# A change to a kernel

A Trainium2 kernel in Tile. Each change is traced through the code before it is run; then its result is given, and at the end why.

## The inputs

The reference program's inputs, by name, type and shape:

~~~text
x: float32 [4, 512, 512]
ctx_2048: float32 [4, 512, 512]
g_xattn: float32 [2]
g_ffn: float32 [2]
L0_xattn_w: float32 [512]
L0_xattn_u: float32 [512]
L0_ffn_w1: float32 [2048, 512]
L0_ffn_w2: float32 [2048, 512]
L0_ffn_w3: float32 [512, 2048]
L1_xattn_wq: float32 [512, 512]
L1_xattn_bq: float32 [512]
L1_xattn_wkv: float32 [1024, 512]
L1_xattn_bkv: float32 [1024]
L1_xattn_wp: float32 [512, 512]
L1_xattn_bp: float32 [512]
L1_ffn_gamma: float32 [512]
L1_ffn_W: float32 [512, 512]
~~~

## The kernel

This version passes the check below. Parts that the changes do not touch are left out, as marked.

~~~python
import math
from itertools import groupby
from contextlib import ExitStack
import concourse.bass as bass
import concourse.tile as tile
from concourse import mybir
from concourse.masks import make_identity
from concourse._compat import with_exitstack
F32 = mybir.dt.float32
F32R = mybir.dt.float32r
BF16 = mybir.dt.bfloat16
I8 = mybir.dt.int8
I32 = mybir.dt.int32
AF = mybir.ActivationFunctionType
ALU = mybir.AluOpType
AX = mybir.AxisListType
PSUM = bass.MemoryType.PSUM
DRAM = bass.MemoryType.DRAM
P = 128
MAGIC = 12582912.0
LN_EPS = 1e-5
RMS_EPS = 1e-6
NEG_INF = -1e38
# ... lines 24 to 45 left out
):
    nc = tc.nc
    NB, T, D = x.shape
    FF = w1.shape[0]
    NT, NC, NF = T // P, D // P, FF // D
    NH, DH = 16, 32
    NP = NH // 2
    QSCALE = 1.0 / math.sqrt(DH)
    GS = 64
    ROWS = 3
    NG = D // GS
    cp = ctx.enter_context(tc.tile_pool(name="const", bufs=1))
    st = ctx.enter_context(tc.tile_pool(name="state", bufs=4))
    sm = ctx.enter_context(tc.tile_pool(name="small", bufs=4))
    ring = ctx.enter_context(tc.tile_pool(name="ring", bufs=5))
    ff = ctx.enter_context(tc.tile_pool(name="ffn", bufs=2))
    wk = ctx.enter_context(tc.tile_pool(name="wkv", bufs=1))
    psum = {}
    dr = ctx.enter_context(tc.tile_pool(name="scratch", bufs=1, space=DRAM))
    ident = cp.tile([P, P], F32, name="ident")
    make_identity(nc, ident)
    identb = cp.tile([P, P], BF16, name="identb")
    nc.vector.tensor_copy(identb, ident)
    ones = cp.tile([P, P], F32, name="ones")
    nc.gpsimd.memset(ones, 1.0)
    comb = cp.tile([P, 2, DH], F32, name="comb")
# ... lines 72 to 78 left out
    magic = cp.tile([P, 2], F32, name="magic")
    nc.gpsimd.memset(magic[:, 0:1], MAGIC)
    nc.gpsimd.memset(magic[:, 1:2], -MAGIC)
    wqT = cp.tile([P, NC, D], BF16, name="wqT")
    wpT = cp.tile([P, NC, D], BF16, name="wpT")
    wfT = cp.tile([P, NC, D], BF16, name="wfT")
    gates = cp.tile([P, 4], F32, name="gates")
    wc = cp.tile([P, NC], F32, name="wc")
    uc = cp.tile([P, NC], F32, name="uc")
    wcn = cp.tile([P, NC], F32, name="wcn")
    ucn = cp.tile([P, NC], F32, name="ucn")
    bqc = cp.tile([P, NC], F32, name="bqc")
    bp_b = cp.tile([P, D], F32, name="bp_b")
    gamma_b = cp.tile([P, D], F32, name="gamma_b")
    sq = cp.tile([P, NC], F32, name="sq")
    swp_b = cp.tile([P, D], F32, name="swp_b")
    coef = cp.tile([P, 4], F32, name="coef")
    wD = [[dr.tile([P, NC, D], F32, name=f"wD{m}_{f}") for f in range(NF)] for m in range(3)]
    cD = [dr.tile([P, NC, T], F32, name=f"cD{b}") for b in range(NB)]
    kD = [[dr.tile([2, P, T], F32, name=f"kD{b}_{g}") for g in range(NC)] for b in range(NB)]
    vD = [dr.tile([P, NT, D], F32, name=f"vD{b}") for b in range(NB)]
    qD = [[dr.tile([2, P, T], F32, name=f"qD{b}_{g}") for g in range(NC)] for b in range(NB)]
    def psum_tile(name, tag, dtype=F32):
        pool, bufs = psum["now"]
        return pool.tile([P, D], dtype, name=name, tag=tag, bufs=bufs[tag])
    def bank(name, dtype=F32):
        return psum_tile(name, "m", dtype)
    def behind(ins, other):
        tc.add_manual_dep(
            ins.ins,
            other.ins.name,
            mybir.DependencyInfo(
                mybir.DependencyClass.NoSync, mybir.DependencyReason.DATA
            ),
        )
    turn = {"on": True}
    def in_turn(ins):
        if "on" in turn:
            if "ahead" in turn:
                behind(ins, turn["ahead"])
            turn["last"] = ins
        return ins
    def next_turn():
        if "last" in turn:
            turn["ahead"] = turn["last"]
    def matmul(*args, **kwargs):
        return in_turn(nc.tensor.matmul(*args, **kwargs))
    def transpose(*args):
        return in_turn(nc.tensor.transpose(*args))
    def blocks(a):
        return a.rearrange("p (c q) -> p c q", q=P)
    def bcast(row):
        return row.unsqueeze(0).to_broadcast([P, row.shape[0]])
    def columns(row):
        return row.rearrange("(c p) -> p c", p=P)
    def rsqrt(v, n):
        half = sm.tile([P, n], I32, name="rs_half", tag="rs_half")
        nc.vector.tensor_scalar(half, v.bitcast(I32), 1, None, ALU.logical_shift_right)
        y = sm.tile([P, n], F32, name="rs_y", tag="rs_y")
# ... lines 138 to 140 left out
        for _ in range(3):
            t = sm.tile([P, n], F32, name="rs_t", tag="rs_t")
            nc.vector.scalar_tensor_tensor(t, y, -0.5, v, ALU.mult, ALU.mult)
            nc.vector.tensor_tensor(t, t, y, ALU.mult)
            y2 = sm.tile([P, n], F32, name="rs_y", tag="rs_y")
# ... lines 146 to 148 left out
    def rsqrt_aside(v, n):
        half = sm.tile([P, n], I32, name="rs_half", tag="rs_half")
        nc.vector.tensor_scalar(half, v.bitcast(I32), 1, None, ALU.logical_shift_right)
        y = sm.tile([P, n], F32, name="rs_y", tag="rs_y")
# ... lines 153 to 155 left out
        for _ in range(3):
            t = sm.tile([P, n], F32, name="rs_t", tag="rs_t")
# ... lines 158 to 160 left out
            y2 = sm.tile([P, n], F32, name="rs_y", tag="rs_y")
# ... lines 162 to 164 left out
    def layernorm(xb, rms=False, tiles=range(NT), pinned=False):
        n = len(tiles)
        mv = sm.tile([P, n, 2], F32, name="mv", tag="mv")
        for i, t in enumerate(tiles):
            s6 = sm.tile([P, 6], F32, name="s6", tag="s6")
# ... lines 170 to 173 left out
        v = sm.tile([P, n], F32, name="ln_v", tag="ln_v")
# ... lines 175 to 180 left out
        r = sm.tile([P, 2, n], F32, name="ln_r", tag="ln_r", bufs=6)
# ... lines 182 to 184 left out
    def centred(dst, xb, r, t):
        nc.scalar.activation(dst, xb[:, t, :], AF.Identity, bias=r[t][1], scale=r[t][0])
    def centred_aside(dst, xb, r, t):
        nc.gpsimd.tensor_scalar(dst, xb[:, t, :], r[t][0], r[t][1], ALU.mult, ALU.add)
    def absmax(dst, src):
        nc.vector.tensor_reduce(dst, src, AX.X, ALU.max, apply_absolute_value=True)
    def quantise(dst, src, rscale, lo, hi=127.0):
        nc.vector.tensor_scalar(src, src, rscale, hi, ALU.mult, ALU.min)
        nc.vector.tensor_scalar(src, src, lo, MAGIC, ALU.max, ALU.add)
        nc.vector.tensor_scalar(dst, src, MAGIC, None, ALU.subtract)
    def int8_scale(s, r, amax):
        nc.vector.tensor_scalar(s, amax, 1.0 / 127.0, 1e-8, ALU.mult, ALU.max)
        nc.vector.reciprocal(r, s)
    def rounded(src, r):
        nc.scalar.activation(src, src, AF.Identity, bias=magic[:, 0:1], scale=r)
    def transposed_rows(dst, src):
        pt = bank("qr_ps")
        for c in range(NC):
            transpose(pt[:, c * P : (c + 1) * P], src[:, c * P : (c + 1) * P], ident)
        nc.scalar.activation(dst, blocks(pt), AF.Identity, bias=magic[:, 1:2])
    def in_steps(chains, delay):
        ahead = []
        for j, chain in enumerate(chains):
            lag = delay * j if isinstance(delay, int) else delay[j]
            ahead += [(k + lag, -j, chain) for k in range(10)]
        for _, group in groupby(sorted(ahead, key=lambda a: a[:2]), key=lambda a: a[0]):
            went = False
            for _, _, chain in group:
                went = next(chain, None) is not None or went
                next_turn()
            if went:
                yield
    def split(half, src, bias):
        nc.scalar.activation(half[:, 0, :], src, AF.Identity, bias=bias)
        nc.vector.scalar_tensor_tensor(
            half[:, 1, :], src, bias, half[:, 0, :].bitcast(F32), ALU.add, ALU.subtract
        )
    def vectors():
        for i, g in enumerate((g_xattn, g_ffn)):
            nc.sync.dma_start(out=gates[:, 2 * i : 2 * i + 2], in_=bcast(g))
        nc.scalar.activation(gates, gates, AF.Tanh)
        with nc.allow_non_contiguous_dma(reason="a few short vectors, once"):
            nc.sync.dma_start(out=wc, in_=columns(wkv_w))
            nc.sync.dma_start(out=uc, in_=columns(wkv_u))
            nc.sync.dma_start(out=bqc, in_=columns(bq))
        nc.vector.tensor_scalar(bqc, bqc, QSCALE, None, ALU.mult)
        nc.vector.tensor_scalar(wcn, wc, -1.0, None, ALU.mult)
        nc.vector.tensor_scalar(ucn, uc, -1.0, None, ALU.mult)
    class Weights:
        def __init__(self, pool):
            self.pool = pool
            self.raw, self.sign, self.wT, self.ints = {}, {}, {}, {}
            self.asum = cp.tile([P, 3, NF, NC], F32, name="asum")
            self.sp = cp.tile([P, NC], F32, name="sp")
        def load(self, key, src):
            wn = self.pool.tile([P, NC, D], F32, name="wn", tag="wn", bufs=2)
            nc.sync.dma_start(out=wn, in_=src.rearrange("(j p) c -> p j c", p=P))
            self.raw[key] = wn
# ... lines 243 to 255 left out
        def fetch(self, m, f):
            cut = slice(f * D, (f + 1) * D)
            self.load((m, f), (w1[cut, :], w2[cut, :], w3[:, cut])[m])
        def magnitudes(self, m, f, after=None):
            wn = self.raw.pop((m, f))
            for j in range(NC):
                ins = nc.scalar.activation(
                    wn[:, j, :],
                    wn[:, j, :],
                    AF.Abs,
                    accum_out=self.asum[:, m, f, j : j + 1],
                )
                if after is not None:
                    behind(ins, after)
        def signs(self, m, f, sums=True):
            sg = self.pool.tile([P, NC, D], BF16, name="sg", tag="sg", bufs=2)
            ins = nc.scalar.activation(sg, self.raw[m, f], AF.Sign)
            if f == 0 and m < 2:
                behind(ins, exps[NC - 1])
            self.sign[m, f] = sg
            if sums:
                self.magnitudes(m, f, ins)
            else:
                del self.raw[m, f]
        def turned(self, m, f):
            wT = ring.tile([P, NC, D], F32R, name="wT", tag="w")
            yield from self.transposed(
                self.sign.pop((m, f)), lambda c: wT[:, c, :], m + f if f else None
            )
            nc.sync.dma_start(out=wD[m][f], in_=wT.bitcast(F32))
            self.wT[m, f] = wT
        def mean_abs(self, sums, count):
            tot = bank("tot_ps")[:, 0:1]
            matmul(tot, lhsT=ones, rhs=sums, start=True, stop=True)
            m = sm.tile([P, 1], F32, name="mean", tag="mean")
            nc.vector.tensor_scalar(m, tot, 1.0 / count, None, ALU.mult)
            return m
        def mean(self, m):
            s = sm.tile([P, 1], F32, name="asum1", tag="asum1")
            nc.vector.tensor_reduce(
                s, self.asum[:, m].rearrange("p f j -> p (f j)"), AX.X, ALU.add
            )
            return self.mean_abs(s, FF * D)
        def up_scales(self):
            nc.vector.tensor_scalar(coef[:, 0:1], self.mean(0), 0.5, None, ALU.mult)
            nc.vector.tensor_tensor(coef[:, 1:2], coef[:, 0:1], self.mean(1), ALU.mult)
        def down_scale(self):
            nc.vector.tensor_tensor(coef[:, 2:3], self.mean(2), gates[:, 2:3], ALU.mult)
        def rounded(self, key):
            wn = self.raw.pop(key)
            am = sm.tile([P, NC], F32, name="w_am", tag="w_am")
            absmax(am, wn)
            s = sq if key == "q" else self.sp
            r = sm.tile([P, NC], F32, name="w_r", tag="w_r")
            int8_scale(s, r, am)
            wi = self.pool.tile([P, NC, D], BF16, name="wi", tag="sg", bufs=2)
            for j in range(NC):
                quantise(wi[:, j, :], wn[:, j, :], r[:, j : j + 1], -127.0)
            self.ints[key] = wi
            if key == "q":
                nc.vector.tensor_scalar(sq, sq, QSCALE, None, ALU.mult)
        def ternary_sums(self):
            wn = self.raw["f"]
            part = sm.tile([P, GS], F32, name="w_part", tag="w_part", bufs=1)
            self.fsum = fsum = cp.tile([P, 1], F32, name="fsum")
            pieces = wn.rearrange("p j c -> p (j c)").rearrange("p (a c) -> p a c", a=GS)
            nc.vector.tensor_reduce(part, pieces, AX.X, ALU.add, apply_absolute_value=True)
            nc.vector.tensor_reduce(fsum, part, AX.X, ALU.add)
        def ternary(self):
            wn = self.raw.pop("f")
            mf = self.mean_abs(self.fsum, D * D)
            nc.vector.tensor_scalar(mf, mf, 1e-5, None, ALU.add)
            nc.vector.tensor_scalar(
                coef[:, 3:4], mf, gates[:, 3:4], 1.0 / 127.0, ALU.mult, ALU.mult
            )
            rf = cp.tile([P, 1], F32, name="rf")
            nc.vector.reciprocal(rf, mf)
            wi = self.pool.tile([P, NC, D], BF16, name="wi", tag="sg", bufs=2)
            for j in range(NC):
                quantise(wi[:, j, :], wn[:, j, :], rf, -1.0, 1.0)
            self.ints["f"] = wi
        def ints_turned(self, key):
            dst = {"q": wqT, "p": wpT, "f": wfT}[key]
            yield from self.transposed(self.ints.pop(key), lambda c: dst[:, c, :], 0)
        def output_scales(self):
            pb = bank("pb_ps")
            for j in range(NC):
                full = self.pool.tile([P, P], F32, name="w_full", tag="w_full", bufs=2)
                nc.vector.tensor_copy(full, self.sp[:, j : j + 1].to_broadcast([P, P]))
                transpose(pb[:, j * P : (j + 1) * P], full, ident)
            nc.vector.tensor_scalar(swp_b, pb, gates[:, 1:2], None, ALU.mult)
            nc.sync.dma_start(out=bp_b, in_=bcast(bp))
            nc.vector.tensor_scalar(bp_b, bp_b, gates[:, 1:2], None, ALU.mult)
    class Context:
        def __init__(self, pool):
            self.pool = pool
            self.bkc = pool.tile([P, NC], F32, name="bkc")
            self.bv_b = gamma_b
            self.wkvT = pool.tile([P, NC, 2 * D], F32, name="wkvT")
            self.cT, self.cn, self.raw = {}, {}, []
            self.second = st.tile([P, NC, T], F32, name="cT1", tag="xb")
        def transposed(self, dst, src):
            pt = bank("ct_ps")
            for c in range(NC):
                transpose(pt[:, c * P : (c + 1) * P], src[:, c * P : (c + 1) * P], ident)
            nc.scalar.copy(dst, blocks(pt))
        def fetch(self, b):
            if b < 2:
                cn = [
                    ff.tile([P, 2, D], F32, name="cn", tag=("xp", "hr")[b], bufs=3 - b)
                    for _ in range(2)
                ]
            else:
                whole = self.pool.tile([P, NC, D], F32, name="cn", tag="wn", bufs=2)
                cn = [whole[:, 2 * h : 2 * h + 2, :] for h in range(2)]
            rows = cond[b].rearrange("(j p) c -> p j c", p=P)
            for h in range(2):
                nc.sync.dma_start(out=cn[h], in_=rows[:, 2 * h : 2 * h + 2, :])
            self.cn[b] = cn
        def load(self, b):
            if b == 1:
                cT = self.second
            else:
                cT = self.pool.tile([P, NC, T], F32, name=f"cT{b}", tag="cT")
            self.cT[b] = cT
            for t in range(NT):
                self.transposed(cT[:, :, t * P : (t + 1) * P], self.cn[b][t // 2][:, t % 2, :])
            del self.cn[b]
            if b > 1:
                nc.sync.dma_start(out=cD[b], in_=cT)
        def weights(self, i):
            wn = ring.tile([P, NC, D], F32, name="wkv_n", tag="w")
            half = wkv[i * D : (i + 1) * D, :]
            nc.sync.dma_start(out=wn, in_=half.rearrange("(j p) c -> p j c", p=P))
            self.raw.append(wn)
            if i:
                return
            with nc.allow_non_contiguous_dma(reason="a short vector, once"):
                nc.sync.dma_start(out=self.bkc, in_=columns(bkv[0:D]))
            nc.sync.dma_start(out=self.bv_b, in_=bcast(bkv[D : 2 * D]))
        def weights_turned(self, i):
            wn = self.raw[i]
            for j in range(NC):
                at = i * D + j * P
                self.transposed(self.wkvT[:, :, at : at + P], wn[:, j, :])
        def keys_values(self, b, tag):
            cT = self.cT[b]
            store = lambda: None
            for g in range(NC):
                kp = psum_tile("k_ps", tag)
# ... lines 406 to 413 left out
                half = self.pool.tile([P, 2, T], F32R, name="k_half", tag="k_half", bufs=2)
# ... lines 415 to 420 left out
            for t in range(NT):
# ... lines 422 to 430 left out
                V = self.pool.tile([P, D], F32, name="V", tag="k_half", bufs=2)
# ... lines 432 to 436 left out
    def load_batch(b):
        xb = st.tile([P, NT, D], F32, name=f"xb{b}", tag="xb")
        rows = x[b].rearrange("(t p) d -> p t d", p=P)
        if b:
            nc.sync.dma_start(out=xb, in_=rows)
        else:
            for t in range(NT):
                nc.sync.dma_start(out=xb[:, t, :], in_=rows[:, t, :])
        return xb
    exps = {}
    def wkv_layer(b, xb):
        kT = wk.tile([P, NC, T], F32, name=f"wk_k{b}", tag="wk_k")
# ... lines 449 to 453 left out
        for t in range(NT):
            if b or t == 0:
                xn = wk.tile([P, D], F32, name="wk_xn", tag="wk_v")
            else:
                xn = ff.tile([P, D], F32, name="wk_xn", tag="ff_a", bufs=3)
# ... lines 459 to 464 left out
        def chunk(c):
            def row(name):
                if b == 0 and c % 3:
                    return ff.tile([P, T + 1], F32, name=name, tag=(None, "ff_a", "xp")[c % 3], bufs=3)
                return wk.tile([P, T + 1], F32, name=name, tag=name)
            if b > 1:
                v = wk.tile([P, T], F32, name="wk_v", tag="wk_v")
# ... lines 472 to 479 left out
            if b == 0 and c < 3:
                e = ring.tile([P, 4, T], F32, name="wk_e", tag="w")
            else:
                e = wk.tile([P, 4, T], F32, name="wk_e", tag="wk_e")
# ... lines 484 to 536 left out
    def grouped(a):
        return a.rearrange("p (g c) -> p g c", c=GS)
    def quantised(src):
        s = sm.tile([P, NG], F32, name="qg_s", tag="qg_s")
        absmax(s, grouped(src))
        nc.vector.tensor_scalar(s, s, 1e-5, 1.0 / 127.0, ALU.max, ALU.mult)
        r = sm.tile([P, NG], F32, name="qg_r", tag="qg_r")
        nc.vector.reciprocal(r, s)
        qi = ff.tile([P, D], I8, name="qg_i", tag="qg_i", bufs=1)
# ... lines 546 to 548 left out
        qb = ff.tile([P, D], BF16, name="qg_b", tag="qg_b", bufs=1)
# ... lines 550 to 554 left out
    def parts(src, tag, bufs, pool=None):
        pt = bank("tp_ps")
        for c in range(NC):
            transpose(pt[:, c * P : (c + 1) * P], src[:, c * P : (c + 1) * P], ident)
        part = (pool or ff).tile([P, 2, D], F32R, name=tag, tag=tag, bufs=bufs)
        nc.scalar.copy(part[:, 0, :], pt)
        nc.vector.tensor_tensor(
            part[:, 1, :], pt, part[:, 0, :].bitcast(F32), ALU.subtract
        )
        return part
    def ffn_layer(xb, made=None):
# ... lines 566 to 568 left out
        def inputs(t):
            xn = ff.tile([P, D], F32, name="ff_xn", tag="ff_a", bufs=3)
            centred(xn, xb, r, t)
            hidden[t] = quantised(xn)
        def inputs_parts(t):
            last = t == 3 and made
            xparts[t] = parts(hidden.pop(t), "xp", 1 if last else 3, made.pool if last else None)
        def weights(m, f):
            if made:
                wT[m, f] = made.wT.pop((m, f))
            else:
                wT[m, f] = ring.tile([P, NC, D], F32R, name="wT", tag="w")
                nc.sync.dma_start(out=wT[m, f].bitcast(F32), in_=wD[m][f])
# ... lines 582 to 596 left out
        def gate(hp):
            z = ff.tile([P, D], F32, name="ff_z", tag="ff_a", bufs=3)
            nc.scalar.activation(z, hp, AF.Tanh, scale=coef[:, 0:1])
            nc.vector.scalar_tensor_tensor(z, z, 1.0, hp, ALU.add, ALU.mult)
            return z
        def gated(t, f, z, hp):
            nc.vector.scalar_tensor_tensor(z, hp, coef[:, 1:2], z, ALU.mult, ALU.mult)
            hidden[t, f] = quantised(z)
        def gate_parts(t, f):
            hparts[t, f] = parts(hidden.pop((t, f)), "hr", 2)
        def down(t, f):
# ... lines 608 to 612 left out
            for c in range(NC):
                for n in range(2):
                    matmul(
                        acc[t],
                        lhsT=part[:, n, c * P : (c + 1) * P],
                        rhs=wT[2, f][:, c, :],
                        start=(f == 0 and c == 0 and n == 0),
                        stop=(f == NF - 1 and c == NC - 1 and n == 1),
                    )
            if f == NF - 1:
# ... lines 623 to 625 left out
                )
        units = [
            (size * k + i, f) for k in range(NT // size) for f in range(NF) for i in range(size)
        ]
        for t in range(size):
# ... lines 631 to 633 left out
            yield
        for t in range(0 if size < NT else NT, size):
            inputs_parts(t)
            yield
        if not made:
            weights(0, 0)
            weights(1, 0)
        for n in range(len(units) + 2):
            now = n < len(units)
            if now:
                t, f = units[n]
                i = t % size
                if i == min(1, size - 1) and not made:
                    weights(2, f)
                after = units[n + 1] if n + 1 < len(units) else None
                if after and after[1] != f and not made:
                    weights(0, after[1])
                z = gate(up(t, f, 0))
            yield
            if n > 1:
                down(*units[n - 2])
            yield
            if size == NT and n + 1 < NT:
                inputs_parts(n + 1)
                next_turn()
            if now:
                gated(t, f, z, up(t, f, 1))
            if now and after and after[1] != f and not made:
                weights(1, after[1])
            yield
            if 0 < n <= len(units):
                gate_parts(*units[n - 1])
            if now and size < NT:
                next_turn()
                if (t, f) in ((0, 1), (1, 2)):
                    inputs(f + 1)
                elif (t, f) in ((1, 1), (1, 3)):
                    inputs_parts(2 if f == 1 else 3)
            if n < len(units) + 1:
                yield
    whole = {}
    def attention_layer(b, xb, pool, tiles=range(NT)):
        lo, n = tiles[0] * P, len(tiles) * P
        alone = b == NB - 1
        if b not in whole:
            whole[b] = (
                pool.tile([P, NC, T], BF16, name="at_xqT", tag="at_xqT", bufs=1),
                pool.tile([P, T], F32, name="at_sxb", tag="at_sxb", bufs=1),
                pool.tile([P, NT, D], F32, name="at_o", tag="at_o", bufs=1),
            )
        xqT, sxb, o_all = whole[b]
        def row(name, dtype=F32):
            return pool.tile([P, D], dtype, name=name, tag="at_row", bufs=ROWS)
        def prepared(t, r):
            xn = row("at_xn")
            centred_aside(xn, xb, r, t)
            s = sm.tile([P, 2], F32, name="at_s", tag="at_s")
            yield True
            absmax(s[:, 0:1], xn)
            int8_scale(s[:, 0:1], s[:, 1:2], s[:, 0:1])
            rounded(xn, s[:, 1:2])
            full = row("at_full")[:, 0:P]
            nc.gpsimd.tensor_scalar(full, ones, s[:, 0:1], None, ALU.mult)
            yield True
            transposed_rows(xqT[:, :, t * P : (t + 1) * P], xn)
            sp = bank("sx_ps")[:, 0:P]
            transpose(sp, full, ident)
            nc.scalar.copy(sxb[:, t * P : (t + 1) * P], sp)
            nc.gpsimd.tensor_tensor(xb[:, t, :], xb[:, t, :], bp_b, ALU.add)
            yield True
        for t in tiles[::2]:
            r = layernorm(xb, tiles=range(t, t + 2))
            yield from in_steps([prepared(t, r), prepared(t + 1, r)], 1)
        qR, kR, V, PT, sums, made, lanes, out_s = {}, {}, {}, {}, {}, {}, {}, {}
        def rows(a):
            return slice(DH * a, DH * (a + 1))
        def project(g):
            qp = bank("q_ps")[:, 0:n]
            for c in range(NC):
                matmul(
                    qp,
                    lhsT=wqT[:, c, g * P : (g + 1) * P],
                    rhs=xqT[:, c, lo : lo + n],
                    start=(c == 0),
                    stop=(c == NC - 1),
                )
            q = row("at_q")[:, 0:n]
            nc.vector.scalar_tensor_tensor(
                q, qp, sq[:, g : g + 1], sxb[:, lo : lo + n], ALU.mult, ALU.mult
            )
            half = [row("at_half", F32R)[:, 0:n] for _ in range(2)]
            bias = bqc[:, g : g + 1]
            nc.scalar.activation(half[0], q, AF.Identity, bias=bias)
            nc.vector.scalar_tensor_tensor(
                half[1], q, bias, half[0].bitcast(F32), ALU.add, ALU.subtract
            )
            for i in range(2):
                nc.sync.dma_start(out=qD[b][g][i, :, lo : lo + n], in_=half[i].bitcast(F32))
        def stack(dst, src, order):
            for a, i in enumerate(order):
                nc.sync.dma_start(
                    out=dst[rows(a), :, :].bitcast(F32),
                    in_=src[i].rearrange("(j p) t -> p j t", p=DH),
                )
        def pair(p):
            return slice(64 * (p % 2), 64 * (p % 2) + 64)
        def fetch_keys(p):
            resident[:] = resident[-1:] + [p]
            kR[p] = pool.tile([P, 2, T], F32R, name="at_kR", tag="at_kR")
            stack(kR[p], kD[b][p // 2][:, pair(p), :], (0, 1, 0, 1))
        def fetch_queries(k):
            p, h = units[k]
            qR[k] = pool.tile([P, 2, 2 * P], F32R, name="at_qR", tag="at_qR", bufs=3)
            at = lo + 2 * P * h
            stack(qR[k], qD[b][p // 2][:, pair(p), at : at + 2 * P], (0, 0, 1, 1))
        def fetch_values(g):
            V[g] = pool.tile([P, NT, P], F32, name="at_V", tag="at_V")
            nc.sync.dma_start(out=V[g], in_=vD[b][:, :, g * P : (g + 1) * P])
        units = [(p, h) for p in range(NP) for h in range(len(tiles) // 2)]
        if alone:
            units[-8:] = [(p, h) for h in range(2) for p in ((4, 5, 6, 7), (7, 4, 5, 6))[h]]
        resident = []
        def next_keys(k):
            for j in range(k + 1, len(units)):
                p = units[j][0]
                if p not in resident:
                    if resident[0] not in [u[0] for u in units[k + 1 : j]]:
                        fetch_keys(p)
                    return
        def scores(k, i, t):
            p, h = units[k]
            if k not in sums:
                sums[k] = sm.tile([P, 2, 2], F32, name="at_sum", tag="at_sum")
            at = t * P
            sp = psum_tile("s_ps", "hp")
            matmul(
                sp, lhsT=qR[k][:, i, at : at + P], rhs=kR[p][:, i, :], start=True, stop=True
            )
            nm = sm.tile([P, 1], F32, name="at_nm", tag="at_nm", bufs=8)
            nc.vector.tensor_reduce(nm, sp, AX.X, ALU.max, negate=True)
            lanes[k, i, t] = pool.tile([P, T], F32, name="at_P", tag="at_P", bufs=6)
            nc.scalar.activation(
                lanes[k, i, t],
                sp,
                AF.Exp,
                bias=nm,
                accum_out=sums[k][:, t, i : i + 1],
            )
        def turned(k, i, t):
            if k not in PT:
                PT[k] = pool.tile([P, 2, NT, 2 * P], F32, name="at_PT", tag="at_PT", bufs=1)
            w = lanes.pop((k, i, t))
            pt = psum_tile("pt_ps", "acc" if alone else "m")
            for m in range(NT):
                transpose(pt[:, m * P : (m + 1) * P], w[:, m * P : (m + 1) * P], ident)
            dst = PT[k][:, i, :, t * P : (t + 1) * P]
            if alone and i:
                made[k] = nc.vector.tensor_copy(dst, blocks(pt))
            else:
                made[k] = nc.scalar.copy(dst, blocks(pt))
        def values(k):
            p, h = units[k]
            acc = bank("o_ps")[:, 0 : 2 * P]
            for m in range(2):
                for i in range(2):
                    for a in range(2):
                        mm = matmul(
                            acc[rows(2 * i + a), :],
                            lhsT=V[p // 2][:, 2 * a + m, rows(2 * (p % 2) + i)],
                            rhs=PT[k][:, i, 2 * a + m, :],
                            start=(m == 0),
# ... lines 805 to 808 left out
            out_s[k] = pool.tile([P, 2 * P], F32, name="at_os", tag="at_os", bufs=1)
            nc.scalar.copy(out_s[k], acc)
        def collect(k):
            p, h = units[k]
            os = out_s.pop(k)
            pt = bank("ot_ps")[:, 0:P]
            for t in range(2):
                matmul(
                    pt[:, t * 64 : (t + 1) * 64],
                    lhsT=os[:, t * P : (t + 1) * P],
                    rhs=comb.rearrange("p i d -> p (i d)"),
                    start=True,
                    stop=True,
                )
            rt = sm.tile([P, 2, 2], F32, name="at_rt", tag="at_rt")
            nc.vector.reciprocal(rt, sums.pop(k))
            at = tiles[0] + 2 * h
            nc.vector.tensor_tensor(
                o_all[:, at : at + 2, p * 64 : p * 64 + 64].rearrange(
                    "p t (i d) -> p t i d", d=DH
                ),
                pt.rearrange("p (t i d) -> p t i d", i=2, d=DH),
                rt.unsqueeze(3).to_broadcast([P, 2, 2, DH]),
                ALU.mult,
            )
        project(0)
        fetch_keys(0)
        fetch_values(0)
        fetch_queries(0)
        yield
        project(1)
        fetch_queries(1)
        yield
        def project_out(t):
            s = sm.tile([P, 2], F32, name="at_s", tag="at_s")
            o = o_all[:, t, :]
            absmax(s[:, 0:1], o)
            int8_scale(s[:, 0:1], s[:, 1:2], s[:, 0:1])
            rounded(o, s[:, 1:2])
            yield True
            oqT = pool.tile([P, NC, P], BF16, name="at_oqT", tag="at_oqT")
            transposed_rows(oqT, o)
            yield True
            pp = bank("p_ps")
            for c in range(NC):
                matmul(
                    pp, lhsT=oqT[:, c, :], rhs=wpT[:, c, :], start=(c == 0), stop=(c == NC - 1)
                )
            y = row("at_y")
            nc.vector.scalar_tensor_tensor(y, pp, s[:, 0:1], swp_b, ALU.mult, ALU.mult)
            (nc.vector if alone else nc.gpsimd).tensor_tensor(
                xb[:, t, :], xb[:, t, :], y, ALU.add
            )
            yield True
        def together(chains):
            for _ in chains[0]:
                for chain in chains[1:]:
                    next(chain, None)
                next_turn()
                yield True
        def end(ts):
            yield from together([project_out(t) for t in ts])
            means, scale = statistics(xb, ts)
            yield from together([ternary(b, xb, pool, t, means, scale) for t in ts])
        ahead, behind_it = end((0, 1)), end((2, 3))
        def aside(k, i):
            for _ in range({(-3, 1): 1, (-2, 1): 1, (-1, 0): 2}.get((k - len(units), i), 0)):
                if alone:
                    next_turn()
                    next(ahead)
        for k in range(len(units) + 2):
            now, before = k < len(units), 0 < k <= len(units)
            for i in range(2):
                if now:
                    scores(k, i, 0)
            yield
            if k > 1:
                values(k - 2)
            next_turn()
            for i in range(2):
                if before:
                    turned(k - 1, i, 0)
            aside(k, 0)
            yield
            for i in range(2):
                if now:
                    scores(k, i, 1)
            yield
            for i in range(2):
                if before:
                    turned(k - 1, i, 1)
            next_turn()
            if k > 1:
                collect(k - 2)
            if now:
                p, h = units[k]
                next_keys(k)
                if h == 0 and p % 2 == 0 and p // 2 + 2 < NC:
                    next_turn()
                    project(p // 2 + 2)
                if p % 2 and h == (0 if alone else 1) and p // 2 + 1 < NC:
                    fetch_values(p // 2 + 1)
                if k + 2 < len(units):
                    fetch_queries(k + 2)
            aside(k, 1)
            yield
        if alone:
            for one in (ahead, behind_it, ahead):
                next_turn()
                next(one)
                yield
            yield from behind_it
        else:
            yield from in_steps([project_out(t) for t in tiles], 1)
    def statistics(xb, tiles):
        n = len(tiles)
        mv = sm.tile([P, n, 2], F32, name="mv", tag="mv")
        for i, t in enumerate(tiles):
            s6 = sm.tile([P, 6], F32, name="s6", tag="s6")
            nc.vector.bn_stats(s6, xb[:, t, :])
            nc.vector.bn_aggr(mv[:, i, :], s6)
        v = sm.tile([P, n], F32, name="ln_v", tag="ln_v")
        nc.vector.tensor_scalar(v, mv[:, :, 1], LN_EPS, RMS_EPS, ALU.add, ALU.mult)
        nc.vector.tensor_tensor(v, v, mv[:, :, 1], ALU.add)
        y = rsqrt_aside(v, n)
        m = sm.tile([P, n], F32, name="ln_m", tag="ln_m")
        nc.vector.tensor_scalar(m, mv[:, :, 0], -1.0, None, ALU.mult)
        at = {t: slice(i, i + 1) for i, t in enumerate(tiles)}
        return {t: m[:, at[t]] for t in tiles}, {t: y[:, at[t]] for t in tiles}
    def ternary(b, xb, pool, t, r, scale=None):
        last = b == NB - 1
        xn = pool.tile([P, D], F32, name="tf_xn", tag="at_row", bufs=ROWS)
        s = sm.tile([P, 3], F32, name="tf_s", tag="tf_s")
        if last:
            nc.vector.scalar_tensor_tensor(
                xn, xb[:, t, :], r[t], gamma_b, ALU.add, ALU.mult
            )
            absmax(s[:, 0:1], xn)
            nc.vector.tensor_scalar(s[:, 0:1], s[:, 0:1], scale[t], 1e-5, ALU.mult, ALU.add)
        else:
            centred_aside(xn, xb, r, t)
            nc.gpsimd.tensor_tensor(xn, xn, gamma_b, ALU.mult)
            yield True
            absmax(s[:, 0:1], xn)
            nc.vector.tensor_scalar(s[:, 0:1], s[:, 0:1], 1e-5, None, ALU.add)
        nc.vector.reciprocal(s[:, 1:2], s[:, 0:1])
        if last:
            nc.vector.tensor_scalar(
                s[:, 1:2], s[:, 1:2], scale[t], 127.0, ALU.mult, ALU.mult
            )
        else:
            nc.vector.tensor_scalar(s[:, 1:2], s[:, 1:2], 127.0, None, ALU.mult)
        nc.vector.tensor_tensor(s[:, 2:3], s[:, 0:1], coef[:, 3:4], ALU.mult)
        rounded(xn, s[:, 1:2])
        yield True
        xT = pool.tile([P, NC, P], BF16, name="tf_xT", tag="at_oqT")
        transposed_rows(xT, xn)
        yield True
        fp = bank("f_ps")
        for c in range(NC):
            matmul(fp, lhsT=xT[:, c, :], rhs=wfT[:, c, :], start=(c == 0), stop=(c == NC - 1))
        xt = xb[:, t, :]
        nc.vector.scalar_tensor_tensor(xt, fp, s[:, 2:3], xt, ALU.mult, ALU.add)
        nc.sync.dma_start(out=out[b, t * P : (t + 1) * P, :], in_=xt)
        yield True
    def ternary_layer(b, xb, pool):
        r = layernorm(xb, rms=True)
        yield from in_steps([ternary(b, xb, pool, t, r) for t in range(NT)], 1)
    def next_batch(b):
        xs[b] = load_batch(b)
        yield
        yield from wkv_layer(b, xs[b])
    def late(make):
        yield from make()
    def place(line):
        k = line["step"]
        for start, end, steps in line["parts"]:
            if k < steps:
                at = start + (end - start) * k / steps
                return (math.floor(at * SLOTS) + 0.8) / SLOTS if line["aside"] else at
            k -= steps
        return end
    def run(until):
        while lines:
            now = min(lines, key=place)
            if place(now) > until:
                return
            try:
                next(now["gen"])
                now["step"] += 1
                next_turn()
            except StopIteration:
                lines.remove(now)
    lines = []
    SLOTS = NT * NF + 1
    def line(gen, *parts, aside=False):
        lines.append({"gen": gen, "parts": parts, "step": 0, "aside": aside})
    xs = {}
    with (
        tc.tile_pool(name="boot", bufs=1) as boot,
        tc.tile_pool(name="boot_ps", bufs=1, space=PSUM) as boot_ps,
    ):
# ... lines 1011 to 1013 left out
        def event(place, *calls):
            def once():
                for call in calls:
                    call()
                yield
            line(once(), (place, place, 1))
        def at_us(us):
            return 0.3 * us / 88.0
        def at_unit(n):
            return 0.3 + 0.67 * n / 16.0
        xs[0] = load_batch(0)
        vectors()
        context.weights(0)
        context.fetch(0)
        context.weights(1)
        context.fetch(1)
        line(
            wkv_layer(0, xs[0]),
            (at_us(3.0), at_us(9.0), 4),
            (at_us(11.0), at_us(15.0), 4),
# ... lines 1034 to 1058 left out
        ):
            event(at_us(fetch), lambda m=m, f=f: made.fetch(m, f))
            do = made.magnitudes if f else made.signs
            event(at_us(use), lambda m=m, f=f, do=do: do(m, f))
        for m, us in ((0, 49.0), (1, 58.0)):
            line(made.turned(m, 0), (at_us(us), at_us(us + 8.0), 4))
        event(at_unit(-0.05), made.up_scales)
        for m, f, load, sign, end in (
            (2, 0, -0.4, 0.5, 1.6),
            (0, 1, 0.5, 1.5, 2.6),
# ... lines 1069 to 1076 left out
        ):
            event(at_unit(load), lambda m=m, f=f: made.fetch(m, f))
            event(at_unit(sign), lambda m=m, f=f: made.signs(m, f, m == 2))
            line(made.turned(m, f), (at_unit(end - 0.8), at_unit(end + 0.1), 4))
        event(at_unit(12.0), made.down_scale)
        for b, load, over, start in ((2, 0.7, 2.0, 3.6), (3, 9.0, 9.75, 9.8)):
            event(at_unit(load), lambda b=b: context.fetch(b))
            event(at_unit(over), lambda b=b: context.load(b))
            line(
                late(lambda b=b: context.keys_values(b, "m")),
                (at_unit(start + 0.2), at_unit(start + 6.0), 8),
            )
        for key, w, load in (("q", wq, 11.0), ("p", wp, 12.1), ("f", wf, 13.3)):
            event(at_unit(load), lambda key=key, w=w: made.load(key, w))
            if key == "f":
                event(at_unit(load + 0.8), made.ternary_sums)
                event(at_unit(load + 1.2), made.ternary)
            else:
                event(at_unit(load + 1.0), lambda key=key: made.rounded(key))
            line(made.ints_turned(key), (at_unit(load + 1.6), at_unit(load + 2.4), 4))
        event(at_unit(14.7), made.output_scales)
        line(
            late(lambda: ffn_layer(xs[0], made)),
            (at_us(67.0), at_us(70.0), 3),
            (at_us(76.0), at_us(76.0), 1),
            (at_unit(0), at_unit(16), 64),
            (at_unit(16), at_unit(16.4), 7),
        )
        line(next_batch(1), (at_unit(0.5), at_unit(0.5), 1), (at_unit(0.6), at_unit(0.6), 1), (at_unit(2.0), at_unit(5.0), 4), (at_unit(5.0), at_unit(14.0), 32))
        for b in (2, 3):
            line(
                next_batch(b),
                (b - 1.0 - 4.2 / SLOTS, b - 1.0 - 4.2 / SLOTS, 1),
                (b - 1.0 - 3.2 / SLOTS, b - 1.0 - 3.2 / SLOTS, 1),
                (b - 1.0 + 1.8 / SLOTS, b - 1.0 + 5.8 / SLOTS, 4),
                (b - 1.0 + 5.05 / SLOTS, b - 1.0 + 13.05 / SLOTS, 32),
            )
        run(0.99)
    nc.sync.dma_start(out=gamma_b, in_=bcast(gamma))
    ps = ctx.enter_context(tc.tile_pool(name="ps", bufs=1, space=PSUM))
    psum["now"] = ps, {"m": 3, "hp": 3, "acc": 2}
    at = ctx.enter_context(tc.tile_pool(name="att", bufs=2))
    for b in range(NB):
        if b:
            early = (0.99, 1.0, 4) if b == 1 else (b - 0.19, b - 0.1, 3), (b - 0.08, b, 1)
            line(
                late(lambda b=b: ffn_layer(xs[b])),
                *((early[0],) if b == 1 else early),
                (b, b + 16 / SLOTS, 64),
                (b + 16 / SLOTS, b + 17.75 / SLOTS, 7),
            )
        start = b + 1 + 4.95 / SLOTS
        end = start + 18 / SLOTS
        line(
            late(lambda b=b: attention_layer(b, xs[b], at)),
            (b + 1.0 if b == 0 else b + 0.7, b + 1.03 if b == 0 else b + 0.9, 4),
            (b + 1 + 1.7 / SLOTS, b + 1 + 3.7 / SLOTS, 4),
            (b + 1 + 3.75 / SLOTS, b + 1 + 4.35 / SLOTS, 2),
            (start, end, 72),
            (end, end + 2.4 / SLOTS, 6),
            (end + 2.4 / SLOTS, end + 3.4 / SLOTS, 4),
        )
        if b < NB - 1:
            line(
                late(lambda b=b: ternary_layer(b, xs[b], at)),
                (end + (3 if b < NB - 2 else 4.5) / SLOTS, end + (8 if b < NB - 2 else 12) / SLOTS, 7),
                aside=True,
            )
    run(NB + 9)
_INS = [
    "x",
    "ctx_2048",
    "g_xattn",
    "g_ffn",
# ... lines 1151 to 1164 left out
def kernel(**inputs):
    import numpy as _np
    import concourse.bacc as _bacc
    from concourse.bass_utils import run_bass_kernel_spmd as _run
    nc = _bacc.Bacc("TRN2", target_bir_lowering=False, num_devices=1)
    arrays, args = {}, []
    for name in _INS:
        a = _np.ascontiguousarray(inputs[name])
        arrays[f"in_{name}_dram"] = a
        args.append(
            nc.dram_tensor(
# ... lines 1176 to 1179 left out
    args.append(nc.dram_tensor("out_0_dram", shape, F32, kind="ExternalOutput").ap())
# ... lines 1181 to 1185 left out
~~~

## The check

Each version is built for the chip and then run in the instruction-level simulator with its race detector on. The run must end, and the outputs must be finite and agree with the reference within bounds. A version can fail by a data race, a semaphore race, a deadlock, NaN or inf, wrong values, a read of memory that it has not written, or a refusal by the build. The simulator fills memory that was never written with NaN and refuses most reads of bytes that still belong to an earlier tile. Tile gives a tile its slot at its first write; tiles of one tag take their slots in the order in which the code first writes them, while other ready work may be reordered; a deadlock over slots is found when the kernel is built.

## Change 1, to the kernel above

~~~diff
--- before.py
+++ after.py
@@ -738,7 +738,6 @@
         def pair(p):
             return slice(64 * (p % 2), 64 * (p % 2) + 64)
         def fetch_keys(p):
-            resident[:] = resident[-1:] + [p]
             kR[p] = pool.tile([P, 2, T], F32R, name="at_kR", tag="at_kR")
             stack(kR[p], kD[b][p // 2][:, pair(p), :], (0, 1, 0, 1))
         def fetch_queries(k):
@@ -749,17 +748,9 @@
         def fetch_values(g):
             V[g] = pool.tile([P, NT, P], F32, name="at_V", tag="at_V")
             nc.sync.dma_start(out=V[g], in_=vD[b][:, :, g * P : (g + 1) * P])
-        units = [(p, h) for p in range(NP) for h in range(len(tiles) // 2)]
-        if alone:
-            units[-8:] = [(p, h) for h in range(2) for p in ((4, 5, 6, 7), (7, 4, 5, 6))[h]]
-        resident = []
-        def next_keys(k):
-            for j in range(k + 1, len(units)):
-                p = units[j][0]
-                if p not in resident:
-                    if resident[0] not in [u[0] for u in units[k + 1 : j]]:
-                        fetch_keys(p)
-                    return
+        halves = len(tiles) // 2
+        ahead = 3 - halves
+        units = [(p, h) for p in range(NP) for h in range(halves)]
         def scores(k, i, t):
             p, h = units[k]
             if k not in sums:
@@ -832,13 +823,23 @@
                 ALU.mult,
             )
         project(0)
-        fetch_keys(0)
-        fetch_values(0)
-        fetch_queries(0)
+        if not alone:
+            fetch_keys(0)
+            fetch_values(0)
+            fetch_queries(0)
         yield
         project(1)
-        fetch_queries(1)
+        if not alone:
+            fetch_queries(1)
         yield
+        if alone:
+            fetch_keys(0)
+            fetch_queries(0)
+            yield
+            fetch_keys(1)
+            fetch_values(0)
+            fetch_queries(1)
+            yield
         def project_out(t):
             s = sm.tile([P, 2], F32, name="at_s", tag="at_s")
             o = o_all[:, t, :]
@@ -866,16 +867,11 @@
                     next(chain, None)
                 next_turn()
                 yield True
-        def end(ts):
+        def end():
+            ts = tiles
             yield from together([project_out(t) for t in ts])
             means, scale = statistics(xb, ts)
             yield from together([ternary(b, xb, pool, t, means, scale) for t in ts])
-        ahead, behind_it = end((0, 1)), end((2, 3))
-        def aside(k, i):
-            for _ in range({(-3, 1): 1, (-2, 1): 1, (-1, 0): 2}.get((k - len(units), i), 0)):
-                if alone:
-                    next_turn()
-                    next(ahead)
         for k in range(len(units) + 2):
             now, before = k < len(units), 0 < k <= len(units)
             for i in range(2):
@@ -888,7 +884,6 @@
             for i in range(2):
                 if before:
                     turned(k - 1, i, 0)
-            aside(k, 0)
             yield
             for i in range(2):
                 if now:
@@ -902,22 +897,19 @@
                 collect(k - 2)
             if now:
                 p, h = units[k]
-                next_keys(k)
-                if h == 0 and p % 2 == 0 and p // 2 + 2 < NC:
-                    next_turn()
-                    project(p // 2 + 2)
-                if p % 2 and h == (0 if alone else 1) and p // 2 + 1 < NC:
+                if h == 0:
+                    if p + ahead < NP:
+                        fetch_keys(p + ahead)
+                    if p % 2 == 0 and p // 2 + 2 < NC:
+                        next_turn()
+                        project(p // 2 + 2)
+                if h == halves - 1 and p % 2 and p // 2 + 1 < NC:
                     fetch_values(p // 2 + 1)
                 if k + 2 < len(units):
                     fetch_queries(k + 2)
-            aside(k, 1)
             yield
         if alone:
-            for one in (ahead, behind_it, ahead):
-                next_turn()
-                next(one)
-                yield
-            yield from behind_it
+            yield from end()
         else:
             yield from in_steps([project_out(t) for t in tiles], 1)
     def statistics(xb, tiles):
@@ -1127,20 +1119,42 @@
             )
         start = b + 1 + 4.95 / SLOTS
         end = start + 18 / SLOTS
-        line(
-            late(lambda b=b: attention_layer(b, xs[b], at)),
-            (b + 1.0 if b == 0 else b + 0.7, b + 1.03 if b == 0 else b + 0.9, 4),
-            (b + 1 + 1.7 / SLOTS, b + 1 + 3.7 / SLOTS, 4),
-            (b + 1 + 3.75 / SLOTS, b + 1 + 4.35 / SLOTS, 2),
-            (start, end, 72),
-            (end, end + 2.4 / SLOTS, 6),
-            (end + 2.4 / SLOTS, end + 3.4 / SLOTS, 4),
-        )
         if b < NB - 1:
             line(
+                late(lambda b=b: attention_layer(b, xs[b], at)),
+                (b + 1.0 if b == 0 else b + 0.7, b + 1.03 if b == 0 else b + 0.9, 4),
+                (b + 1 + 1.7 / SLOTS, b + 1 + 3.7 / SLOTS, 4),
+                (b + 1 + 3.75 / SLOTS, b + 1 + 4.35 / SLOTS, 2),
+                (start, end, 72),
+                (end, end + (2.4 if b < NB - 2 else 3.6) / SLOTS, 6),
+            )
+            line(
                 late(lambda b=b: ternary_layer(b, xs[b], at)),
-                (end + (3 if b < NB - 2 else 4.5) / SLOTS, end + (8 if b < NB - 2 else 12) / SLOTS, 7),
+                *(
+                    ((end + 3 / SLOTS, end + 8 / SLOTS, 7),)
+                    if b < NB - 2
+                    else ((end + 4 / SLOTS, end + 11 / SLOTS, 7),)
+                ),
                 aside=True,
+            )
+            continue
+        def on(n):
+            return b + 1 + (3.95 + n) / SLOTS
+        for h in range(2):
+            n = 8 * h + 0.001 * h
+            rows, queries = (
+                ((b + 0.7, b + 0.9, 4), (b + 15.8 / SLOTS, b + 17.8 / SLOTS, 2)),
+                ((on(1.8), on(5.8), 4), (on(5.85), on(6.6), 2)),
+            )[h]
+            line(
+                late(lambda b=b, h=h: attention_layer(b, xs[b], at, range(2 * h, 2 * h + 2))),
+                rows,
+                queries,
+                (on(n - 2.15 + h * 0.95), on(n - 0.19), 1),
+                (on(n - 0.19), on(n - 0.19), 1),
+                (on(n), on(n + 10), 40),
+                (on(n + 9.8), on(n + 12.8), 3),
+                (on(n + 13.9), on(n + 17.9), 3),
             )
     run(NB + 9)
 _INS = [
~~~

### Trace

1. The diff, hunk by hunk.
- `fetch_keys`: the `resident` bookkeeping goes (tag `at_kR`, 2 slots).
- `units`: the reordering and `next_keys` go; `halves = len(tiles) // 2` and `ahead = 3 - halves` arrive.
- Prologue: the last batch gets two extra yields for keys 0 and 1, V 0 and queries 0 and 1.
- `end`, `aside`: one `end()` over all tiles of the call.
- Loop tail: keys are fetched at `p + ahead`, and the `project` and `fetch_values` conditions are rewritten.
- Lines: batch 3 runs as two generators, tiles 0-1 (H0) and 2-3 (H1). Batch 2's projection spreads over 3.6 slots, and the ternary line of batch 2 moves.

2. Do names and shapes hold? `ahead` is now an integer and its generator users are gone. The new outer `rows` is shadowed inside `attention_layer`. `whole[b]` gives H1 the tiles that H0 made. For tiles 2-3, `lo` = 256, `n` = 256, and `fetch_queries` reads 256 columns at `lo`, which that half's `project` writes. This closes.

3. Do the step counts fit? H0 yields 4 (rows), 2 (projects), 1 + 1 (fetches), 40 (10 trips of 4), 3 (`project_out`) and 3 (`ternary` when last). The parts give 4, 2, 1, 1, 40, 3, 3. They match.

4. Positions below are in slots of 1/17 after place 4. Batch 2's loop starts at -12.05 and ends at 5.95. Its six projection steps stand at 5.95, 6.55, 7.15, 7.75, 8.35 and 8.95. H0's loop trip k starts at 3.95 + k. H1's rows stand at 5.75, 6.75, 7.75 and 8.75.

5. Can a key slot be claimed too soon? Batch 2 reads key 6 last at 1.45, and H0 fetches key 0 at 1.80. Key 7 is read last at 3.45, and key 1 comes at 3.76. In H0, key k+2 follows both score steps of k. H1 takes keys at 10.75 and 11.76, after H0's reads at 10.45 and 11.45. Every claim follows the last read.

6. Queries (3 slots) and V (2 slots)? H0's queries come at 1.80, 3.76 and 4.70, after reads at 1.45, 2.45 and 3.45. V[1] comes at 5.70, after batch 2's last `values` at 5.20. Nothing collides here either.

7. `at_PT` has one slot. Batch 2's `values(15)` and H0's first `turned` share place 5.20. If rounding puts H0 first, its copies wait, but its transposes use `acc` while `values` uses `m`, so `values` can still run. No cycle arises.

8. `at_o` has one slot. H0's first write to its `o_all` is `collect(0)`, at trip 2, last step: 3.95 + 2.75 = 6.70. Batch 2's `at_o` is still needed: `yield from in_steps([project_out(t) for t in tiles], 1)` starts tile 3 at 7.75 and reads it in `transposed_rows(oqT, o)` at 8.35. So the multiply of `collect(0)` must wait for transposes written later, and its `ot_ps` bank of tag `m` stays held. `collect(1)` at 7.70 likewise holds a bank. Tag `m` has 3 (`{"m": 3, "hp": 3, "acc": 2}`). Before the change the loop started one slot later and the spread was 2.4 for all batches, though the last projection need not be exact here: with 3.6, tile 3 is read at 8.35, after both collects.

9. Are two held banks fatal alone? No: one bank remains, through which batch 2's `qr_ps` and `p_ps` could pass until tile 3 is transposed. The question becomes whether a third bank gets held before that.

10. `at_row` has `ROWS = 3` slots, shared by all of these generators. First writes in code order:
- 5.75: H1 writes `at_xn` for tile 2 (call it X). It is read last by `transposed_rows` at 7.75.
- 6.70: H0 trip 2 has p = 2, h = 0, so `project(p // 2 + 2)` runs `project(3)`: `at_q`, `half[0]`, `half[1]`.
- 6.75: H1 writes `at_xn` for tile 3, then `at_full` for tile 2.
- 7.15: batch 2's `project_out(0)` writes `at_y`.
X, `at_q` and `half[0]` fill the three slots. The instruction that first writes `half[1]` reads `q` and `half[0].bitcast(F32)`, so neither can be freed first. Only X can make room.

11. Is waiting for X harmful alone? The passing code has such a forward wait: in `in_steps` chain 1 writes its `full` before chain 0 transposes its `xn`, and other ready work overtakes it. What matters is whether X's transposes can run. They need an `m` bank for `qr_ps`.

12. First writes on `m` from 6.70 on:
- 6.70: `ot_ps` of `collect(0)`, held for `at_o` (step 8). Then `q_ps`, freed by the write of `q`.
- 7.15: `qr_ps` of batch 2 tile 1, freed; `p_ps` of tile 0, whose reader writes `at_y`. That row stands behind `half[1]` in tag order, so the bank is held until X is freed.
- 7.20: `o_ps` of `values(1)`, freed by the copy to `out_s`. Some of `values` is left out, but its allocation and this copy are printed.
- 7.70: `ot_ps` of `collect(1)`, held for `at_o`.
- 7.75: `qr_ps` of batch 2 tile 2, `p_ps` of tile 1, and `qr_ps` for X. No bank is left.

13. Can any holder let go? The two `ot_ps` need `at_o` freed, hence tile 3's transposes at 8.35, which need an `m` bank later in the order. `p_ps` needs a row behind `half[1]`, hence X freed, hence X's `qr_ps`, also a later `m` bank. Moving ready work ahead does not help, since the tag order is fixed and all three releases lie behind the fourth claim. A tie at 7.75 only swaps claims that are already blocked. The circle closes.

14. Does the old schedule meet this? H1's rows then stood at 1.7 to 3.7, before any `project` in that loop, and the last batch's first collect came at 7.70. The three holders did not meet.

15. Remaining places. The `at_P` and `at_sum` cadences of the generators join one slot apart and fit. `at_s` is never short around 7.75. Both halves write separate columns of `qD`. The bodies of `layernorm`, `down`, `chunk` and `ffn_layer` are partly left out, and nothing above rests on them. The Trainium skill does not say in which order the tiles of one tag take their slots.

16. Weighing: no data fault was found; the slot circle over `m`, `at_o` and `at_row` follows from printed places and tag order, and the build would meet it. The forecast is a deadlock, with some doubt left for the builder's exact release order.

Verdict before the run: it deadlocks (chance of passing: 23 in 100).

### Result

The version deadlocked.

~~~text
DeadlockException: Deadlock detected!
Tile at_s_10856 (needed by I-10857, InstTensorReduce from kernel.py::190) is waiting for a slot of tag 'at_s' (without tag= or offset=, a tile's tag is its name) of pool 'small' (bufs=4); all of that tag's slots are held by at_s_10640, at_s_10641, at_s_10695, at_s_10770.
Tile at_o_9416 (needed by I-10724, InstTensorTensor from kernel.py::817) is waiting for a slot of tag 'at_o' (without tag= or offset=, a tile's tag is its name) of pool 'att' (bufs=1); all of that tag's slots are held by at_o_6854.
Tile at_half_10738 (needed by I-10740, InstTensorScalarPtr from kernel.py::727) is waiting for a slot of tag 'at_row' of pool 'att' (bufs=3); all of that tag's slots are held by at_half_10737, at_q_10735, at_xn_10638.
Tile qr_ps_10862 (needed by I-10863, InstMatmult from kernel.py::127) is waiting for a slot of tag 'm' of pool 'ps' (bufs=3); all of that tag's slots are held by ot_ps_10719, ot_ps_10838, p_ps_10782.
Tile at_kR_10974 (needed by I-10975, InstDMACopy from kernel.py::734) is waiting for a slot of tag 'at_kR' (without tag= or offset=, a tile's tag is its name) of pool 'att' (bufs=2); all of that tag's slots are held by at_kR_10725, at_kR_10844.
Tile at_V_11074 (needed by I-11075, InstDMACopy from kernel.py::750) is waiting for a slot of tag 'at_V' (without tag= or offset=, a tile's tag is its name) of pool 'att' (bufs=2); all of that tag's slots are held by at_V_10600, at_V_10849.
Tile at_qR_11076 (needed by I-11077, InstDMACopy from kernel.py::734) is waiting for a slot of tag 'at_qR' (without tag= or offset=, a tile's tag is its name) of pool 'att' (bufs=3); all of that tag's slots are held by at_qR_10743, at_qR_10851, at_qR_10979.
If the tiles on a line above must be live at the same time, raise bufs= for their tag or give some of them another tag.
  line 1195, in kernel: with tile.TileContext(nc) as tc:
~~~

## Trying a fix

Steps 8, 12 and 13 found it. The message's `m` holders are `ot_ps_10719`, `ot_ps_10838`, `p_ps_10782`; the first two wait on `at_o_6854`, the third behind `at_half_10738`, blocked by `at_xn_10638`. The spread 3.6 keeps batch 2's `at_o` past 6.70, so it must shrink.

~~~diff
--- before.py
+++ after.py
@@ -1127,5 +1127,5 @@
                 (b + 1 + 3.75 / SLOTS, b + 1 + 4.35 / SLOTS, 2),
                 (start, end, 72),
-                (end, end + (2.4 if b < NB - 2 else 3.6) / SLOTS, 6),
+                (end, end + (2.4 if b < NB - 2 else 0.7) / SLOTS, 6),
             )
             line(
~~~

Batch 2's six projection steps now stand from 5.95 to 6.53, before `collect(0)` and `project(3)` at 6.70. `at_o` is then released by earlier code, and every `at_y` precedes `at_half`, leaving banks for X's `qr_ps`. A spread of 2.4 would still put `p_ps` behind that row. The remaining risk is a later circle where batch 2's ternary rows and `at_oqT` meet H1's projects, at 12.70 to 14.80; recounted, one bank stays open there. Chance of passing: 77 in 100.

The patched version passed the check.

The run confirms that ending batch 2's projection before 6.70 removes the deadlock. The open bank forecast for 12.70 to 14.80 was not measured, nor was the patched version run on a chip. "every `at_y` precedes `at_half`" is true only of batch 2's `at_y` against the rows of `project(3)` at 6.70. The patch cures the fault and gives up the wider spread of 3.6, part of the change; 0.7 is also tighter than the 2.4 before the change. A second `at_o` slot or earlier H1 rows might also serve.

## Why change 1 failed

The rule comes from the check: slots of a tag are claimed in code order, and no claim may wait on a release that itself waits behind that claim. Before the change the last batch's first collect came at 7.70, after the old 2.4 spread had put batch 2's tile 3 transposes at 7.55, and its rows for tiles 2 and 3 were prepared before any `project` of that loop.

On a chip. The build stops while the instructions are being ordered, so no program exists and nothing reaches a chip.

The trace in hindsight. The forecast was right, and steps 8 to 13 decided it.

Step 15 is false in "`at_s` is never short around 7.75". All four slots are held: `at_s_10641`, `at_s_10695` and `at_s_10770` likely belong to batch 2's tiles 0, 1 and 2, and `at_s_10640` to H1's tile 2. Tile 3's `at_s_10856` waits, one more wait in the jam. The patched version passed with the four slots unchanged.

The tie left open in step 13 is settled: `qr_ps_10862` is numbered six after `at_s_10856`, which leaves room for just the rest of tile 3's first step and tile 2's `at_oqT`, so it is likely batch 2's tile 2, the first claimant listed in step 12. The doubt of step 16 about release order is settled too. Step 12 touched the partly omitted `values`, but only through its printed allocation and copy.

To carry over. When two passes are made to overlap, list by place every claim on the tags they share, and follow each held slot to the instruction that frees it. Check whether that instruction needs a later claim on a tag already full, small tags such as `at_s` included.
